# A change to a kernel

A Trainium2 kernel in raw Bass. Each change is traced through the code before it is run; then its result is given, and at the end why.

## The inputs

The reference program's inputs, by name, type and shape:

~~~text
L0_attn_x: float32 [2, 1024, 256]
L0_attn_Wq: float32 [256, 256]
L0_attn_Wk: float32 [256, 256]
L0_attn_Wv: float32 [256, 256]
L0_attn_Wo: float32 [256, 256]
L0_ffn_w_gate_up: float32 [2048, 256]
L0_ffn_w_down: float32 [256, 1024]
L1_attn_Wq: float32 [2048, 256]
L1_attn_Wk: float32 [512, 256]
L1_attn_Wv: float32 [512, 256]
L1_attn_Wo: float32 [256, 2048]
L1_attn_Wkc: float32 [32, 128]
L1_attn_Wgslc: float32 [16, 256]
L1_attn_Wgswa: float32 [16, 256]
L1_ffn_w_gate: float32 [1024, 256]
L1_ffn_w_up: float32 [1024, 256]
L1_ffn_w_down: float32 [256, 1024]
L2_attn_W_in: float32 [256, 4640]
L2_attn_b_in: float32 [4640]
L2_attn_conv_w: float32 [2560, 4]
L2_attn_conv_b: float32 [2560]
L2_attn_A_log: float32 [32]
L2_attn_D_param: float32 [32]
L2_attn_dt_bias: float32 [32]
L2_attn_norm_w: float32 [2048]
L2_attn_W_out: float32 [2048, 256]
L2_attn_b_out: float32 [256]
L2_attn_mup_vector: float32 [4640]
L2_ffn_w1: float32 [704, 256]
L2_ffn_w2: float32 [704, 256]
L2_ffn_w3: float32 [256, 704]
L3_attn_Ws: float32 [256, 32]
L3_attn_Wa: float32 [256, 32]
L3_attn_Wo: float32 [256, 256]
L3_attn_bo: float32 [256]
L3_ffn_router_w: float32 [256, 16]
L3_ffn_W1: float32 [16, 256, 512]
L3_ffn_W2: float32 [16, 512, 256]
~~~

## The kernel

This version passes the check below. Parts that the changes do not touch are left out, as marked.

~~~python
import numpy as np
from contextlib import ExitStack
import concourse.bass as bass
from concourse import mybir
F32 = mybir.dt.float32
U32 = mybir.dt.uint32
ALU = mybir.AluOpType
ACT = mybir.ActivationFunctionType
AX = mybir.AxisListType
T = 2048
NT = 16
D = 256
NEG = -1.0e30
X0, XNT0, CONST0, WA0, WF0, WK0, EX0, END = 0, 4096, 8192, 9216, 22528, 28672, 52000, 53200
class Lane:
    def __init__(self, name, sem):
        self.name, self.sem, self.count, self.seen, self.queue = name, sem, 0, {}, []
    def wait(self, tokens):
        for sem, value in tokens:
            if value > self.seen.get(id(sem), 0):
                self.seen[id(sem)] = value
                self.queue.append(lambda e, s=sem, v=value: e.wait_ge(s, v))
    def __call__(self, f, *tokens, mark=True):
# ... lines 24 to 28 left out
        self.queue.append(lambda e, s=self.sem: f(e).then_inc(s, 1))
        return (self.sem, self.count)
    def last(self):
# ... lines 32 to 40 left out
class Ring:
    def __init__(self, bufs):
        self.bufs, self.free, self.at = bufs, [[] for _ in bufs], -1
    def take(self):
        self.at = (self.at + 1) % len(self.bufs)
        return self.at, self.bufs[self.at], self.free[self.at]
    def done(self, i, *tokens):
        self.free[i] = list(flat(tokens))
class Banks:
    def __init__(self, view, n):
        self.view, self.n, self.free, self.at = view, n, [[] for _ in range(n)], 0
    def take(self, two=True):
        w = 2 if two else 1
        self.at += self.at % w
        i = self.at % self.n
        self.at = i + w
        at = slice(i, i + w)
        return at, self.view[:, i * 512:(i + w) * 512], [self.free[j] for j in range(i, i + w)]
    def done(self, at, *tokens):
        for j in range(at.start, at.stop):
            self.free[j] = list(flat(tokens))
class K:
    def __init__(self, nc, ctx, ins, outs):
        self.nc, self.ins, self.outs = nc, ins, outs
        self.A = ctx.enter_context(nc.sbuf_tensor("arena", [128, END], F32))
        self.PS = ctx.enter_context(nc.psum_tensor("ps", [128, 8, 512], F32))
# ... lines 67 to 75 left out
    def sb(self, at, *shape):
        n = int(np.prod(shape))
        assert at + n <= END
        v = self.A[:, at:at + n]
        if len(shape) == 2:
            v = v.rearrange("p (a b) -> p a b", a=shape[0])
        elif len(shape) == 3:
            v = v.rearrange("p (a b c) -> p a b c", a=shape[0], b=shape[1])
        return v
    def dma(self, name, out, in_, *tokens, lane=None):
        if name not in self.dsem:
            self.dsem[name] = [self.mk("d_" + name), 0]
        s = self.dsem[name]
        s[1] += 16
        (lane or self.sp)(lambda e, sem=s[0]: e.dma_start(out, in_).then_inc(sem, 16), *tokens, mark=False)
        return (s[0], s[1])
    def barrier(self):
        lanes = [self.pe, self.act, self.dve, self.pool]
        marks = [l.last() for l in lanes]
        for l in lanes + [self.sp]:
            l.wait(marks)
    def consts(self):
        pool, dve = self.pool, self.dve
        self.ident = self.sb(CONST0, 128)
        self.mask = self.sb(CONST0 + 128, 128)
        self.ones = self.sb(CONST0 + 256, 128)
        self.eps = self.sb(CONST0 + 384, 1)
        self.eps8 = self.sb(CONST0 + 385, 1)
        self.zero1 = self.sb(CONST0 + 386, 1)
        self.misc = CONST0 + 400
        t0 = pool(lambda e: e.memset(self.ident, 0.0))
        t1 = pool(lambda e: e.memset(self.mask, 0.0))
        pool(lambda e: e.memset(self.ones, 1.0))
        pool(lambda e: e.memset(self.eps, 1e-5))
        pool(lambda e: e.memset(self.zero1, 0.0))
        pool(lambda e: e.affine_select(out=self.ident, in_=self.ident, compare_op=ALU.not_equal, fill=1.0,
# ... lines 112 to 118 stand in the diff
        st = self.sb(WK0, 16, 6)
        mv = self.sb(WK0 + 96, 16, 2)
        sd = self.sb(WK0 + 128, 16)
        tmp = Ring([self.sb(WK0 + 256 + 256 * i, 256) for i in range(4)])
        ps = Ring([self.PS[:, i, :] for i in range(8)])
        for i in range(NT):
            t = dve(lambda e, i=i: e.bn_stats(st[:, i, :], X[:, i, :]))
            t = dve(lambda e, i=i: e.bn_aggr(mv[:, i, :], st[:, i, :]), t)
        t = act(lambda e: e.activation(sd, mv[:, :, 1], ACT.Sqrt, bias=self.eps), t)
        trs = dve(lambda e: e.reciprocal(sd, sd), t)
        tl = []
        tm = self.dve.last()
        for i0 in range(0, NT, 4):
            pend = []
            (b0, p0, f0), (b1, p1, f1) = ps.take(), ps.take()
            for i in range(i0, i0 + 4):
                if XN is None:
                    k, xn, fr = tmp.take()
                else:
                    xn, fr = XN[:, i, :], []
                t = dve(lambda e, i=i, xn=xn: e.tensor_scalar(xn, X[:, i, :], mv[:, i, 0:1], sd[:, i:i + 1],
                                                              ALU.subtract, ALU.mult), trs, tm, fr)
                for c, (p, f) in enumerate(((p0, f0), (p1, f1))):
                    t2 = pe(lambda e, p=p, xn=xn, c=c, j=i - i0: e.transpose(
                        p[:, j * 128:j * 128 + 128], xn[:, c * 128:c * 128 + 128], self.ident), t, f)
                if XN is None:
                    tmp.done(k, t2)
            a = act(lambda e, p=p0, i0=i0: e.activation(XNT[:, 0, i0 * 128:i0 * 128 + 512], p, ACT.Copy), t2)
            b = dve(lambda e, p=p1, i0=i0: e.tensor_copy(XNT[:, 1, i0 * 128:i0 * 128 + 512], p), t2)
            ps.done(b0, a)
            ps.done(b1, b)
            tl += [a, b]
        return tl
# ... lines 152 to 155 left out
    def proj(self, ps, lhsT, rhs, n, nk, *tokens):
        for k in range(nk):
            t = self.pe(lambda e, k=k, a=lhsT(k), b=rhs(k): e.matmul(ps, a, b, start=(k == 0), stop=(k == nk - 1)),
                        *tokens, mark=(k == nk - 1))
        return t
    def project_add(self, X, first, n, ring, lhsT, rhs, nk, *tokens):
        for i in range(0, n, 2):
            pi, p, pf = ring.take()
            for j in range(2):
                t = self.proj(p[:, j * 256:j * 256 + 256], lambda k: lhsT(i + j, k), rhs, 256, nk, pf, *tokens)
            x = X[:, first + i:first + i + 2, :]
            t2 = self.dve(lambda e, p=p, x=x: e.tensor_tensor(x, x, p.rearrange("p (a b) -> p a b", a=2), ALU.add), t)
            ring.done(pi, t2)
        return t
    def ffn(self, X, XNT, nf, wg, wu, wd, rows, gate, work, tw, out_scale=None):
        pe, act, dve = self.pe, self.act, self.dve
        g_r = Ring([self.PS[:, i, :] for i in (0, 1)])
        u_r = Ring([self.PS[:, i, :] for i in (2, 3)])
        d_r = Ring([self.PS[:, i, :] for i in (4, 5, 6, 7)])
        tmp = Ring([self.sb(work + 512 * i, 512) for i in range(3)])
        H = Ring([self.sb(work + 1536 + 512 * nf * i, nf, 512) for i in range(2)])
        def up(tt):
            hi, h, hf = H.take()
            done = []
            tok = slice(tt * 512, tt * 512 + 512)
            for f in range(nf):
                r = rows(f)
                gi, g, gf = g_r.take()
                ui, u, uf = u_r.take()
                tg = self.proj(g[:r, :], lambda k: wg(k, f), lambda k: XNT[:, k, tok], 512, 2, gf, tw)
                tu = self.proj(u[:r, :], lambda k: wu(k, f), lambda k: XNT[:, k, tok], 512, 2, uf, tw)
                ti, s, sf = tmp.take()
                ta = act(lambda e, s=s, g=g, r=r: e.activation(s[:r, :], g[:r, :], gate), tg, sf)
                g_r.done(gi, ta)
                td = dve(lambda e, s=s, u=u, r=r, f=f: e.tensor_tensor(h[:r, f, :], s[:r, :], u[:r, :], ALU.mult),
# ... lines 191 to 205 left out
    def attend(self, units, nh, work, score, scale, pscale, pv, rings, npt=4, after=None):
# ... lines 207 to 213 left out
        def scores(n, u, h):
# ... lines 215 to 217 left out
            si, s, sf = s_r.take(nk > 512)
            for c in range(0, nk, 512):
                w = min(512, nk - c)
                t = pe(lambda e, c=c, w=w: e.matmul(s[:, c:c + w], q, k(c, c + w), start=True, stop=True), sf, tk,
                       mark=(c + 512 >= nk))
# ... lines 223 to 246 left out
        def blocks(n, u, tp):
# ... lines 248 to 250 left out
            def tr(j):
                ti, tp_, tf = t_r.take()
# ... lines 253 to 276 left out
        rest, ready, fin = [], [], lambda: None
# ... lines 278 to 300 left out
    def layer0(self, X, XNT):
        pe, act, dve, pool = self.pe, self.act, self.dve, self.pool
        I = self.ins
# ... lines 304 to 310 left out
        tw = [self.dma("w_a", Wq, I["l0_wq"]), self.dma("w_a", Wa, I["l0_wa"]), self.dma("w_a", Wb, I["l0_wb"]),
              self.dma("w_a", Wv, I["l0_wv"]), self.dma("w_a", Wo, I["l0_wo"]), self.dma("w_a", Tq, I["l0_tq"]),
              self.dma("w_a", Tc, I["l0_tc"]), self.dma("w_a", Ts, I["l0_ts"])][-1:]
        tf = [self.dma("w_f", Wgu, I["l0_wgu"]), self.dma("w_f", Wd, I["l0_wd"])][-1:]
# ... lines 315 to 327 left out
        def make_qk(b, ht):
            free = state.get("qfree")
            done = []
            for tt in range(2):
                tok = slice(b * 1024 + tt * 512, b * 1024 + tt * 512 + 512)
                o = slice(tt * 512, tt * 512 + 512)
                W = slice(ht * 128, ht * 128 + 128)
# ... lines 335 to 402 left out
    def layer1(self, X, XNT):
        pe, act, dve, pool = self.pe, self.act, self.dve, self.pool
        I = self.ins
# ... lines 406 to 413 left out
        for dst, src in ((Wq, "l1_wq"), (Wk, "l1_wk"), (Wv, "l1_wv"), (Wo, "l1_wo"), (Tc, "l1_tc"), (Ts, "l1_ts"),
                         (Wg, "l1_wg")):
            tw = self.dma("w_a", dst, I[src])
        self.dma("w_f", Wgu, I["l1_wgu"])
        tf = self.dma("w_f", Wd, I["l1_wd"])
# ... lines 419 to 430 left out
        sg = self.sb(work, 16, 32)
# ... lines 432 to 439 left out
        scale = float(np.float32(1.0) / np.sqrt(np.float32(128.0)))
        def rotate(W, dst, b, tt, *free):
            tok = slice(b * 1024 + tt * 512, b * 1024 + tt * 512 + 512)
            o = slice(tt * 512, tt * 512 + 512)
            si, s, sf = s_r.take(False)
            t = self.proj(s[:, 0:512], W, lambda k: XNT[:, k, tok], 512, 2, sf, tw)
            ti, tm, tf_ = tmp.take()
            t1 = dve(lambda e: e.tensor_tensor(dst[:, o], s[:, 0:512], Tc[:, o], ALU.mult), t, *free)
            dve(lambda e: e.tensor_tensor(tm[0:64, :], s[64:128, 0:512], Ts[64:128, o], ALU.mult), t, tf_)
            t2 = dve(lambda e: e.tensor_tensor(tm[64:128, :], s[0:64, 0:512], Ts[0:64, o], ALU.mult), t, tf_)
# ... lines 450 to 453 left out
        def make_qk(b, g):
            free = state.get("qfree")
            done = []
            for tt in range(2):
# ... lines 458 to 461 left out
                for h in range(4):
                    c = (g * 4 + h) * 128
                    done.append(rotate(lambda k: Wq[:, k, c:c + 128], Q[:, h, :], b, tt, free))
            state[(b, g)] = done
        def make_v(b):
            for i in range(8):
                oi, o, of = t_r.take()
                tok = slice(b * 1024 + i * 128, b * 1024 + i * 128 + 128)
                t = self.proj(o, lambda k: XNT[:, k, tok], lambda k: Wv[:, k, :], 512, 2, of, tw)
                t = act(lambda e, o=o, i=i: e.activation(V[:, i, :], o, ACT.Copy), t, state.get("vfree"))
# ... lines 472 to 481 left out
        def pv(u, j, PT, t2):
# ... lines 483 to 486 left out
            t = pe(lambda e: e.matmul(o, V[:, j, g * 128:g * 128 + 128], PT, start=(j == 0), stop=(j == qt)),
                   t2, of, state["v"])
            if j == qt:
                dst = aT[:, :, qt * 128:qt * 128 + 128]
                ta = act(lambda e: e.activation(dst, o.rearrange("p (h q) -> p h q", h=4), ACT.Copy), t,
                         state.get("afree"))
# ... lines 493 to 499 left out
        def out_proj(b, g):
            t = self.project_add(X, b * 8, 8, t_r, lambda i, k: aT[:, k, i * 128:i * 128 + 128],
# ... lines 502 to 508 left out
                    lambda u, h: G[:, u[0] * 8 + u[2], u[1] * 4 + h:u[1] * 4 + h + 1], pv, (s_r, t_r), 3, after_score)
        self.barrier()
        self.ffn(X, XNT, 8, lambda k, f: Wgu[:, k, f * 128:f * 128 + 128],
                 lambda k, f: Wgu[:, k, 1024 + f * 128:1024 + f * 128 + 128], lambda k: Wd[:, k, :],
                 lambda f: 128, ACT.Silu, WK0, tf)
        self.barrier()
    def layer2(self, X, XNT):
        pe, act, dve, pool = self.pe, self.act, self.dve, self.pool
        I = self.ins
        Win = self.sb(WA0, 2, 4640)
        Wout = self.sb(WA0 + 9280, 16, 256)
        W12 = self.sb(WA0 + 13376, 2, 1408)
        W3 = self.sb(WA0 + 16192, 6, 256)
        Crep = self.sb(WA0 + 17728, 1024)
        sel = Ring([self.sb(WA0 + 18752 + 128 * i, 128) for i in range(2)])
        ident4 = self.sb(EX0, 512)
        dt = self.sb(EX0 + 512, 16, 32)
        vec = self.sb(self.misc, 204)
        mup, bin_, cw, cb, Dv, nw = (vec[:, 0:36], vec[:, 36:72], vec[:, 72:152], vec[:, 152:172], vec[:, 172:188],
                                     vec[:, 188:204])
        bm = self.sb(self.misc + 204, 36)
        dv = self.sb(self.misc + 240, 4, 32)
# ... lines 531 to 538 stand in the diff
        for i in range(NT):
            tx = pool(lambda e, i=i: e.tensor_tensor(X[:, i, :], X[:, i, :], bout, ALU.add), tw, dve.last())
        tbm = dve(lambda e: e.tensor_tensor(bm, bin_, mup, ALU.mult), tw)
        self.barrier()
# ... lines 543 to 549 stand in the diff
        CP = self.sb(WK0 + 18448, 1024)
        R = self.sb(WK0 + 19472, 2048)
        Zr = Ring([self.sb(WK0 + 21520 + 512 * i, 512) for i in range(2)])
        Bd = Ring([self.sb(WK0 + 22544 + 128 * i, 4, 32) for i in range(2)])
        Hb = Ring([self.sb(WK0 + 22800 + 256 * i, 256) for i in range(2)])
        ach = self.sb(self.misc + 368, 8)
        aR = Ring([self.PS[:, i, :] for i in (0, 1)])
        bR = Ring([self.PS[:, i, :] for i in (2, 3)])
        sR = Ring([self.PS[:, i, 0:64] for i in (4, 7)])
        yR = Ring([self.PS[:, i, :] for i in (5, 6)])
        ai, ap_, af = aR.take()
        for i in range(NT):
            t = self.proj(ap_[:, i * 32:i * 32 + 32], lambda k: XNT[:, k, i * 128:i * 128 + 128],
                          lambda k: Win[:, k, 4608:4640], 32, 2, tw)
        W = [self.sb(WK0 + 512 * i, 16, 32) for i in range(6)]
        wide = lambda r: dv[:, r:r + 1, :].broadcast_to([128, 16, 32])
        pv3 = ap_.rearrange("p (a b) -> p a b", a=16)
        t = dve(lambda e: e.tensor_tensor(W[0], pv3, wide(0), ALU.add), t)
        aR.done(ai, t)
        t = dve(lambda e: e.tensor_tensor(W[0], W[0], wide(1), ALU.mult), t)
        tv = dve(lambda e: e.tensor_tensor(W[0], W[0], wide(2), ALU.add), t)
        t = dve(lambda e: e.tensor_scalar(W[1], W[0], -1.0, None, ALU.mult), tv)
        t = dve(lambda e: e.tensor_tensor(W[1], W[0], W[1], ALU.min), t)
        te = act(lambda e: e.activation(W[2], W[1], ACT.Exp), t)
        tA = act(lambda e: e.activation(dv[:, 3, :], dv[:, 3, :], ACT.Exp), tw)
        t = dve(lambda e: e.tensor_scalar(W[3], W[2], 2.0, None, ALU.add), te)
        t = dve(lambda e: e.reciprocal(W[3], W[3]), t)
        ts = dve(lambda e: e.tensor_tensor(W[3], W[2], W[3], ALU.mult), t)
        tz = dve(lambda e: e.tensor_tensor(W[4], W[3], W[3], ALU.mult), ts)
        t = dve(lambda e: e.tensor_scalar(W[5], W[4], 2.0 / 17.0, 2.0 / 15.0, ALU.mult, ALU.add), tz)
        for n in (13, 11, 9, 7, 5, 3, 1):
            t = dve(lambda e: e.tensor_tensor(W[5], W[5], W[4], ALU.mult), t)
            t = dve(lambda e, n=n: e.tensor_scalar(W[5], W[5], 2.0 / n, None, ALU.add), t)
        t = dve(lambda e: e.tensor_tensor(W[5], W[5], W[3], ALU.mult), t)
        t2 = dve(lambda e: e.tensor_scalar(W[0], W[0], 0.0, None, ALU.max), tv)
        tdt = dve(lambda e: e.tensor_tensor(dt, W[0], W[5], ALU.add), t, t2)
        t = dve(lambda e: e.tensor_tensor(W[1], dt, wide(3), ALU.mult), tdt, tA)
        t = act(lambda e: e.activation(W[1], W[1], ACT.Exp, scale=-1.0), t)
        for j in range(4):
            bi, bp, bf = bR.take()
            for i in range(4):
                t2 = pe(lambda e, i=i, bp=bp, j=j: e.transpose(bp[0:32, i * 128:i * 128 + 128], W[1][:, j * 4 + i, :],
                                                              self.ident), t, bf)
            t3 = dve(lambda e, bp=bp, j=j: e.tensor_copy(R[0:32, j * 512:j * 512 + 512], bp[0:32, :]), t2)
            bR.done(bi, t3)
        for c in range(16):
            o = slice(c * 128, c * 128 + 128)
# ... lines 597 to 602 stand in the diff
        self.barrier()
        def raw(col, tile, slot, b, *free):
            for tt in range(2):
                tok = slice(b * 1024 + tt * 512, b * 1024 + tt * 512 + 512)
                ai, p, af = aR.take()
                t = self.proj(p, lambda k: Win[:, k, col:col + 128], lambda k: XNT[:, k, tok], 512, 2, af)
                t = act(lambda e, p=p, tt=tt: e.activation(RAW[:, slot, 3 + tt * 512:3 + tt * 512 + 512], p,
                        ACT.Identity, scale=mup[:, tile:tile + 1], bias=bm[:, tile:tile + 1]), t, *free)
# ... lines 611 to 625 stand in the diff
                t = raw(4096 + n * 128, 32 + n, s, b, rfree[s])
                rfree[s], t = conv(s, 16 + n, BC[:, n, :], t, last.get("bc"))
                tbc.append(t)
            for c in range(8):
                bi, bp, bf = bR.take()
# ... lines 631 to 790 stand in the diff
            t = dve(lambda e, n=n, w=w: e.tensor_reduce(st[:, n:n + 1], w, AX.XY, ALU.add, apply_absolute_value=True))
            pi, p, pf = ps.take()
            t = pe(lambda e, n=n, p=p: e.matmul(p[:, 0:1], self.ones, st[:, n:n + 1], start=True, stop=True), t, pf)
            t = dve(lambda e, p=p: e.tensor_scalar(st[:, 3:4], p[:, 0:1], 1.0 / 180224.0, 1e-8, ALU.mult, ALU.add), t)
            ps.done(pi, t)
            t1 = dve(lambda e: e.tensor_scalar(st[:, 4:5], st[:, 3:4], 0.5, None, ALU.mult), t)
            t2 = dve(lambda e: e.tensor_scalar(st[:, 5:6], st[:, 3:4], -0.5, None, ALU.mult), t)
            a, k = (6, 256) if n == 2 else (2, 704)
            tm = tmp[:, 0:1408] if n < 2 else self.sb(WK0 + 512, 1536)
            tm = tm.rearrange("p (a b) -> p a b", a=a)
            t = dve(lambda e, w=w, tm=tm: e.tensor_scalar(tm, w, st[:, 5:6], None, ALU.is_lt), t1, t2)
            t = dve(lambda e, w=w, tm=tm: e.scalar_tensor_tensor(w, w, st[:, 4:5], tm, ALU.is_gt, ALU.subtract), t)
        self.barrier()
        r = lambda f: 64 if f == 5 else 128
        self.ffn(X, XNT, 6, lambda k, f: W12[:, k, f * 128:f * 128 + r(f)],
                 lambda k, f: W12[:, k, 704 + f * 128:704 + f * 128 + r(f)], lambda k: W3[:, k, :],
                 r, ACT.Sigmoid, WK0, tf)
        self.barrier()
    def layer3(self, X, XNT):
        pe, act, dve, pool = self.pe, self.act, self.dve, self.pool
        I = self.ins
        Wsa = self.sb(WA0, 2, 64)
        Wo = self.sb(WA0 + 128, 2, 256)
        bo = self.sb(WA0 + 640, 256)
        Wr = self.sb(WA0 + 896, 2, 16)
        XN = self.sb(WA0 + 1024, 16, 256)
        QT, KT = self.sb(WA0 + 5120, 2048), self.sb(WA0 + 7168, 2048)
        for dst, src in ((Wsa, "l3_wsa"), (Wo, "l3_wo"), (bo, "l3_bo"), (Wr, "l3_wr")):
            tw = self.dma("w_a", dst, I[src])
        E1 = Ring([self.sb(WF0 + 2048 * i, 2, 512) for i in range(3)])
        E2 = [self.sb(WF0 + 2048 * i + 1024, 4, 256) for i in range(3)]
        te = {}
        def load(e):
            i, w1, free = E1.take()
            self.dma(f"e{i}", w1, I["l3_w1"][:, e], free)
            te[e] = (i, w1, E2[i], self.dma(f"e{i}", E2[i], I["l3_w2"][:, e], free))
        for e in range(3):
            load(e)
        self.norm(X, XNT, XN)
        for i in range(NT):
            pool(lambda e, i=i: e.tensor_tensor(X[:, i, :], X[:, i, :], bo, ALU.add), tw, dve.last())
        self.barrier()
        s_r = Banks(self.PS[:, 0:4, :].rearrange("p a b -> p (a b)"), 4)
        t_r = Ring([self.PS[:, i, :] for i in (4, 5, 6)])
        o_r = Ring([self.PS[:, 7, :]])
        LG = self.sb(WK0, 16, 16)
# ... lines 837 to 844 left out
        for i in range(NT):
            t = self.proj(o[:, i * 16:i * 16 + 16], lambda k: XNT[:, k, i * 128:i * 128 + 128], lambda k: Wr[:, k, :],
                          16, 2, of, tw)
# ... lines 848 to 851 left out
        for i in range(NT):
            t1 = dve(lambda e, i=i: e.max(M8[:, i, :], LG[:, i, :]), t)
            t2 = dve(lambda e, i=i: e.max_index(I8[:, i, :].bitcast(U32), M8[:, i, :], LG[:, i, :]), t1)
        ti = dve(lambda e: e.tensor_copy(IF, I8[:, :, 0:2].bitcast(U32)), t2)
        t = dve(lambda e: e.tensor_tensor(PR[:, :, 1], M8[:, :, 1], M8[:, :, 0], ALU.subtract), t1)
        tx = act(lambda e: e.activation(PR[:, :, 1], PR[:, :, 1], ACT.Exp), t)
        t = dve(lambda e: e.tensor_scalar(PR[:, :, 0], PR[:, :, 1], 1.0, None, ALU.add), tx)
        t = dve(lambda e: e.reciprocal(PR[:, :, 0], PR[:, :, 0]), t)
        tp = dve(lambda e: e.tensor_tensor(PR[:, :, 1], PR[:, :, 1], PR[:, :, 0], ALU.mult), t)
# ... lines 861 to 869 left out
        tq = []
        for tt in range(4):
            si, s, sf = s_r.take()
            k5 = slice(tt * 512, tt * 512 + 512)
            t = self.proj(s[0:64, 0:512], lambda k: Wsa[:, k, :], lambda k: XNT[:, k, k5], 512, 2, sf)
            t1 = act(lambda e, s=s, k5=k5: e.activation(QT[0:32, k5], s[0:32, 0:512], ACT.Copy), t)
            t2 = act(lambda e, s=s, k5=k5: e.activation(KT[0:32, k5], s[32:64, 0:512], ACT.Copy,
                                                        scale=float(np.float32(1.0 / np.sqrt(32)))), t)
# ... lines 878 to 886 left out
        def pv(u, j, PT, t2):
# ... lines 888 to 892 left out
            if j == qt:
                st = self.sb(self.misc + (qt % 2) * 32, 4, 8)
                ni, n, nf = nb.take()
                tr = dve(lambda e: e.reciprocal(st[:, 2, 0:1], st[:, 1, 0:1]), t)
# ... lines 897 to 909 left out
                tf = dve(lambda e, o=o: e.tensor_tensor(x, x, o[:, 0:256], ALU.add), td)
# ... lines 911 to 916 left out
    def experts(self, X, XNT, C, te, load, E1):
# ... lines 918 to 920 left out
        H = Ring([self.sb(WK0 + 2048 + 2048 * i, 4, 512) for i in range(3)])
        def up(e_, tt):
            i, w1, w2, tw = te[e_]
            hi, h, hf = H.take()
            tok = slice(tt * 512, tt * 512 + 512)
# ... lines 926 to 962 left out
        X = k.sb(X0, 16, 256)
        XNT = k.sb(XNT0, 2, 2048)
# ... lines 965 to 1003 left out
    lo, hi = np.arange(8), np.arange(8, 16)
# ... lines 1005 to 1034 left out
    cw = i["L2_attn_conv_w"].reshape(20, 128, 4).transpose(1, 0, 2).reshape(128, 80)
# ... lines 1036 to 1052 left out
def kernel(**inputs):
# ... lines 1054 to 1058 left out
    ins = {k: nc.dram_tensor(k, v.shape, mybir.dt.from_np(v.dtype), kind="ExternalInput").ap()
# ... lines 1060 to 1064 left out
~~~

## The check

Each version is built for the chip and then run in the instruction-level simulator with its race detector on. The run must end, and the outputs must be finite and agree with the reference within bounds. A version can fail by a data race, a semaphore race, a deadlock, NaN or inf, wrong values, a read of memory that it has not written, or a refusal by the build. The simulator fills memory that was never written with NaN and refuses most reads of bytes that still belong to an earlier tile.

## Change 1, to the kernel above

~~~diff
--- before.py
+++ after.py
@@ -112,7 +112,7 @@
                                        base=0, pattern=[[-1, 128]], channel_multiplier=1), t0)
         t = pool(lambda e: e.affine_select(out=self.mask, in_=self.mask, compare_op=ALU.is_ge, fill=NEG,
                                            base=0, pattern=[[-1, 128]], channel_multiplier=1), t1)
-        for l in (self.pe, self.act, self.dve):
+        for l in (self.pe, self.act, self.dve, self.pool):
             l.wait([t])
     def norm(self, X, XNT, XN=None):
         pe, act, dve = self.pe, self.act, self.dve
@@ -531,8 +531,6 @@
         bout = self.sb(WK0 + 20000, 256)
         for dst, src in ((Win, "l2_win"), (Wout, "l2_wout"), (vec, "l2_vec"), (dv, "l2_dt"), (bout, "l2_bout")):
             tw = self.dma("w_a", dst, I[src])
-        self.dma("w_f", W12, I["l2_w12"])
-        tf = self.dma("w_f", W3, I["l2_w3"])
         self.norm(X, XNT)
         for i in range(4):
             pool(lambda e, i=i: e.tensor_copy(ident4[:, i * 128:i * 128 + 128], self.ident))
@@ -543,7 +541,11 @@
         BC = self.sb(WK0, 4, 1024)
         BT = self.sb(WK0 + 4096, 8, 256)
         RAW = self.sb(WK0 + 6144, 2, 1032)
-        XC = self.sb(WK0 + 8208, 2, 1024)
+        XCs = [self.sb(WA0 + 13376, 2, 1024), self.sb(WK0 + 8208, 2, 1024)]
+        sqR = Ring([self.sb(WA0 + 16192 + 512 * i, 512) for i in range(2)])
+        rsR = Ring([self.sb(EX0 + 1024 + 8 * i, 8) for i in range(2)])
+        self.mhalf = self.sb(EX0 + 1048, 8)
+        pool(lambda e: e.memset(self.mhalf, -0.5))
         XD = self.sb(WK0 + 10256, 8, 256)
         LT = self.sb(WK0 + 12304, 4, 8, 128)
         Y = self.sb(WK0 + 16400, 2, 1024)
@@ -597,6 +599,9 @@
             t = dve(lambda e, o=o: e.tensor_tensor_scan(R[32:64, o], R[0:32, o], self.ones[0:32, :], 1.0, ALU.mult,
                                                         ALU.mult), t3)
         tR = dve(lambda e: e.memset(R[0:32, 0:2048:128], 0.0), t)
+        dve(lambda e: e.memset(R[64:128, :], 0.0))
+        for k in range(16):
+            dve(lambda e, k=k: e.tensor_scalar(Wout[:, k, :], Wout[:, k, :], nw[:, k:k + 1], None, ALU.mult), tw)
         for h in Hb.bufs:
             pool(lambda e, h=h: e.memset(h, 0.0))
         tpad = pool(lambda e: e.memset(RAW[:, :, 0:3], 0.0))
@@ -611,15 +616,20 @@
                 aR.done(ai, t)
             return t
         def conv(slot, ct, dst, t, *free):
-            t = dve(lambda e: e.tensor_scalar(dst, RAW[:, slot, 0:1024], cw[:, ct * 4:ct * 4 + 1], None, ALU.mult), t,
-                    *free)
+            t = pool(lambda e: e.tensor_scalar(dst, RAW[:, slot, 0:1024], cw[:, ct * 4:ct * 4 + 1], 1.0, ALU.mult,
+                                               ALU.mult), t, *free)
             for k in range(1, 4):
                 t = dve(lambda e, k=k: e.scalar_tensor_tensor(dst, RAW[:, slot, k:k + 1024],
                         cw[:, ct * 4 + k:ct * 4 + k + 1], dst, ALU.mult, ALU.add), t)
             return t, act(lambda e: e.activation(dst, dst, ACT.Silu, bias=cb[:, ct:ct + 1]), t)
+        def merge(*lists):
+            steps = [((i + 0.5) / len(l), n, f) for n, l in enumerate(lists) for i, f in enumerate(l)]
+            for _, _, f in sorted(steps, key=lambda s: (s[0], s[1])):
+                f()
         rfree = [None, None]
-        last = {}
-        for b in range(2):
+        last, S_ = {}, {}
+        sg_t = {}
+        def conv_bc(b):
             tbc = []
             for n in range(4):
                 s = n % 2
@@ -631,160 +641,223 @@
                 for n in range(2):
                     t = pe(lambda e, n=n, bp=bp, c=c: e.transpose(bp[:, n * 128:n * 128 + 128],
                            BC[:, n, c * 128:c * 128 + 128], self.ident), tbc[n], bf)
-                tbt = act(lambda e, bp=bp, c=c: e.activation(BT[:, c, :], bp[:, 0:256], ACT.Copy), t, last.get("bt"))
+                tbt = act(lambda e, bp=bp, c=c: e.activation(BT[:, c, :], bp[:, 0:256], ACT.Copy), t, last.get("bc"))
                 bR.done(bi, tbt)
-            for g in range(8):
-                gg, bt, ct = g % 4, g // 4, 2 + g // 4
+            S_["bc"], S_["bt"] = tbc, tbt
+        def conv_x(b, g):
+            XC = XCs[g % 2]
+            out = []
+            S_["xc", b, g] = tcx = []
+            def one(s):
+                tile = 2 * g + s
+                t = raw(2048 + tile * 128, 16 + tile, s, b, rfree[s])
+                S_["raw", s] = t
+            def two(s):
+                rfree[s], t = conv(s, 2 * g + s, XC[:, s, :], S_["raw", s], last.get(("xc", g % 2)))
+                tcx.append(t)
+            return [lambda: one(0), lambda: one(1), lambda: two(0), lambda: two(1)]
+        def prep(b, g, c4):
+            XC, tcx = XCs[g % 2], S_["xc", b, g]
+            gg, ct = g % 4, 2 + g // 4
+            o = slice(b * 1024 + c4 * 512, b * 1024 + c4 * 512 + 512)
+            w5 = slice(c4 * 512, c4 * 512 + 512)
+            out = []
+            def load():
                 q = slice(32 * gg, 32 * gg + 32)
                 for r in range(4):
-                    tc = self.dma("crep", Crep[32 * r:32 * r + 32, :], BC[q, ct, :], tbc[ct - 0], last.get("crep"))
-                tcx = []
+                    S_["crep"] = self.dma("crep%d" % c4, Crep[32 * r:32 * r + 32, w5], BC[q, ct, w5], S_["bc"],
+                                          last.get(("crep", c4)))
+                if c4 == 0:
+                    gi, sg, gf = sel.take()
+                    S_["sg"] = (gi, sg, pool(lambda e: e.tensor_copy(sg.rearrange("p (a b) -> p a b", a=4),
+                        self.ident[:, 32 + 4 * g:36 + 4 * g].unsqueeze(2).broadcast_to([128, 4, 32])), gf))
+            def scan(h):
+                bi, bp, bf = bR.take()
+                hh = 4 * g + h
+                t = pe(lambda e: e.matmul(bp, self.ident[:, hh:hh + 1].broadcast_to([128, 128]), R[:, o], start=True,
+                                          stop=True), bf)
+                tl = dve(lambda e: e.tensor_tensor_scan(LT[:, h, c4 * 4:c4 * 4 + 4, :].rearrange("p a b -> p (a b)"),
+                         bp, ident4, 0.0, ALU.mult, ALU.add), t, last.get(("main", c4)))
+                bR.done(bi, tl)
+                S_["tl", c4] = tl
+            def cp():
+                gi, sg, tsg = S_["sg"]
+                tc = S_["crep"]
+                bi, bp, bf = bR.take()
+                t = pe(lambda e: e.matmul(bp, sg, R[:, o], start=True, stop=True), tsg, bf)
+                sel.done(gi, t)
+                dve(lambda e: e.tensor_copy(ach[:, c4 * 4:c4 * 4 + 4], bp[:, 127:512:128]), t, last.get(("main", c4)))
+                tcp = dve(lambda e: e.tensor_tensor(CP[:, w5], Crep[:, w5], bp, ALU.mult), t, tc,
+                          last.get(("main", c4)))
+                bR.done(bi, tcp)
+                last["crep", c4] = tcp
+                S_["tcp", c4] = tcp
+            def xd(c):
+                bi, bp, bf = bR.take()
                 for s in range(2):
-                    tile = 2 * g + s
-                    t = raw(2048 + tile * 128, 16 + tile, s, b, rfree[s])
-                    rfree[s], t = conv(s, tile, XC[:, s, :], t, last.get("xc"))
-                    tcx.append(t)
-                for h in range(4):
-                    for c4 in range(2):
-                        bi, bp, bf = bR.take()
-                        hh = 4 * g + h
-                        o = slice(b * 1024 + c4 * 512, b * 1024 + c4 * 512 + 512)
-                        t = pe(lambda e, bp=bp, hh=hh, o=o: e.matmul(bp, self.ident[0:32, hh:hh + 1].broadcast_to(
-                            [32, 128]), R[0:32, o], start=True, stop=True), bf)
-                        tl = dve(lambda e, bp=bp, h=h, c4=c4: e.tensor_tensor_scan(
-                            LT[:, h, c4 * 4:c4 * 4 + 4, :].rearrange("p a b -> p (a b)"), bp, ident4, 0.0, ALU.mult,
-                            ALU.add), t, last.get("lt"))
-                        bR.done(bi, tl)
-                gi, sg, gf = sel.take()
-                tsg = pool(lambda e, g=g, sg=sg: e.tensor_copy(sg[32:64, :].rearrange("p (a b) -> p a b", a=4),
-                           self.ident[32:64, 32 + 4 * g:36 + 4 * g].unsqueeze(2).broadcast_to([32, 4, 32])), gf)
-                for c4 in range(2):
-                    bi, bp, bf = bR.take()
-                    o = slice(b * 1024 + c4 * 512, b * 1024 + c4 * 512 + 512)
-                    t = pe(lambda e, bp=bp, o=o, sg=sg: e.matmul(bp, sg[32:64, :], R[32:64, o], start=True, stop=True),
-                           tsg, bf)
-                    sel.done(gi, t)
-                    dve(lambda e, bp=bp, c4=c4: e.tensor_copy(ach[:, c4 * 4:c4 * 4 + 4], bp[:, 127:512:128]), t,
-                        last.get("h"))
-                    tcp = dve(lambda e, bp=bp, c4=c4: e.tensor_tensor(CP[:, c4 * 512:c4 * 512 + 512],
-                              Crep[:, c4 * 512:c4 * 512 + 512], bp, ALU.mult), t, tc, last.get("cp"))
-                    bR.done(bi, tcp)
-                last["crep"] = tcp
-                txd = []
-                for c in range(8):
-                    bi, bp, bf = bR.take()
+                    t = pe(lambda e, s=s: e.transpose(bp[:, s * 128:s * 128 + 128], XC[:, s, c * 128:c * 128 + 128],
+                                                      self.ident), tcx[s], bf)
+                t = dve(lambda e: e.tensor_tensor(
+                    XD[:, c, :].rearrange("p (h d) -> p h d", h=4), bp[:, 0:256].rearrange("p (h d) -> p h d", h=4),
+                    dt[:, b * 8 + c, 4 * g:4 * g + 4].unsqueeze(2).broadcast_to([128, 4, 64]), ALU.mult), t,
+                    last.get(("main", c4)))
+                bR.done(bi, t)
+                S_["txd", c] = t
+            out = [load]
+            for k in range(4):
+                out += [lambda k=k: scan(k), lambda k=k: xd(4 * c4 + k)]
+            return out + [cp]
+        def main(b, g, c4):
+            XC = XCs[g % 2]
+            bt, ct = g // 4, 2 + g // 4
+            q = slice(32 * (g % 4), 32 * (g % 4) + 32)
+            L = {}
+            def begin():
+                L["y"] = [yR.take(), yR.take()]
+                if c4 == 0:
+                    S_["h"] = None
+            def one(c):
+                o = slice(c * 128, c * 128 + 128)
+                di, bd, df = Bd.take()
+                tl, tbt = S_["tl", c4], S_["bt"]
+                tbd = dve(lambda e: e.tensor_tensor(bd, BT[:, c, 32 * g:32 * g + 32].unsqueeze(1).broadcast_to(
+                    [128, 4, 32]), LT[:, :, c, 127:128].broadcast_to([128, 4, 32]), ALU.mult), tl, tbt, df)
+                bi, bp, bf = bR.take()
+                t = pe(lambda e: e.matmul(bp[:, 0:128], BC[q, bt, o], BC[q, ct, o], start=True, stop=True), bf,
+                       S_["bc"])
+                tm = dve(lambda e: e.tensor_tensor(LT[:, :, c, :], LT[:, :, c, :],
+                         bp[:, 0:128].unsqueeze(1).broadcast_to([128, 4, 128]), ALU.mult), t, tbd)
+                bR.done(bi, tm)
+                L["tm", c] = tm
+                if c < 7:
+                    si, sp_, sf = sR.take()
+                    for h in range(4):
+                        tS = pe(lambda e, h=h: e.matmul(sp_[32 * h:32 * h + 32, :], bd[:, h, :],
+                                XD[:, c, h * 64:h * 64 + 64], start=True, stop=True), tbd, S_["txd", c], sf,
+                                mark=(h == 3))
+                    Bd.done(di, tS)
+                    L["s", c] = (si, sp_, tS)
+                else:
+                    Bd.done(di, tbd)
+            def two(c):
+                o = slice(c * 128, c * 128 + 128)
+                w = slice((c % 4) * 128, (c % 4) * 128 + 128)
+                hcur, tm, tcp = S_["h"], L["tm", c], S_["tcp", c4]
+                for s in range(2):
+                    y, yf = L["y"][s][1], L["y"][s][2]
+                    if c > 0:
+                        pe(lambda e, s=s, y=y: e.matmul(y[:, w], hcur[0][:, s * 128:s * 128 + 128], CP[:, o],
+                           start=True, stop=True, skip_group_check=True), hcur[1], tcp, yf, mark=False)
+                    for k in range(2):
+                        h = 2 * s + k
+                        t = pe(lambda e, h=h, k=k, y=y: e.matmul(y[64 * k:64 * k + 64, w],
+                               XD[:, c, h * 64:h * 64 + 64], LT[:, h, c, :], start=(c == 0), stop=True,
+                               skip_group_check=True), tm, S_["txd", c], yf, mark=(h == 3))
+                if hcur:
+                    Hb.done(hcur[2], t)
+                if c < 7:
+                    si, sp_, tS = L["s", c]
+                    hi, hn, hf = Hb.take()
+                    for h in range(4):
+                        qq, cc = slice(32 * h, 32 * h + 32), slice(64 * h, 64 * h + 64)
+                        if c == 0:
+                            th = dve(lambda e, qq=qq, cc=cc: e.tensor_copy(hn[qq, cc], sp_[qq, :]), tS, hf)
+                        else:
+                            th = dve(lambda e, qq=qq, cc=cc: e.scalar_tensor_tensor(hn[qq, cc], hcur[0][qq, cc],
+                                     ach[qq, c:c + 1], sp_[qq, :], ALU.mult, ALU.add), tS, hf, hcur[1])
+                    sR.done(si, th)
+                    S_["h"] = (hn, th, hi)
+                L["t"] = last["main", c4] = t
+            def gate(s):
+                tile = 2 * g + s
+                tok = slice(b * 1024 + c4 * 512, b * 1024 + c4 * 512 + 512)
+                ai, p, af = aR.take()
+                tz = self.proj(p, lambda k: Win[:, k, tile * 128:tile * 128 + 128], lambda k: XNT[:, k, tok], 512, 2,
+                               af)
+                zi, z, zf = Zr.take()
+                tz = act(lambda e: e.activation(z, p, ACT.Silu, scale=mup[:, tile:tile + 1], bias=bm[:, tile:tile + 1]),
+                         tz, zf)
+                aR.done(ai, tz)
+                L["z", s] = (zi, z, tz)
+            def end(s):
+                w5 = slice(c4 * 512, c4 * 512 + 512)
+                tile = 2 * g + s
+                zi, z, tz = L["z", s]
+                yi, y, _ = L["y"][s]
+                t1 = dve(lambda e: e.scalar_tensor_tensor(Y[:, s, w5], XC[:, s, w5], Dv[:, tile:tile + 1], y, ALU.mult,
+                                                          ALU.add), L["t"], last.get(("y", c4)))
+                yR.done(yi, t1)
+                t2 = dve(lambda e: e.tensor_tensor(Y[:, s, w5], Y[:, s, w5], z, ALU.mult), t1, tz)
+                Zr.done(zi, t2)
+                S_["fin", c4, s] = t2
+                last["xc", g % 2] = t1
+                if (b, g, c4, s) == (1, 6, 1, 1):
+                    self.dma("w_f", W12, I["l2_w12"], t1)
+            k = 4 * c4
+            return [begin, lambda: one(k), lambda: gate(0), lambda: one(k + 1), lambda: two(k), lambda: gate(1),
+                    lambda: one(k + 2), lambda: two(k + 1), lambda: one(k + 3), lambda: two(k + 2), lambda: two(k + 3),
+                    lambda: end(0), lambda: end(1)]
+        def final(b, g, c4):
+            w5 = slice(c4 * 512, c4 * 512 + 512)
+            L = {}
+            def square(s):
+                qi, sq, qf = sqR.take()
+                L["q", s] = (qi, sq, act(lambda e: e.activation(sq, Y[:, s, w5], ACT.Square), S_["fin", c4, s], qf))
+            def var():
+                ai, p, af = aR.take()
+                for i in range(4):
                     for s in range(2):
-                        t = pe(lambda e, s=s, bp=bp, c=c: e.transpose(bp[:, s * 128:s * 128 + 128],
-                               XC[:, s, c * 128:c * 128 + 128], self.ident), tcx[s], bf)
-                    t = dve(lambda e, bp=bp, c=c, g=g, b=b: e.tensor_tensor(
-                        XD[:, c, :].rearrange("p (h d) -> p h d", h=4), bp[:, 0:256].rearrange("p (h d) -> p h d", h=4),
-                        dt[:, b * 8 + c, 4 * g:4 * g + 4].unsqueeze(2).broadcast_to([128, 4, 64]), ALU.mult), t,
-                        last.get("xd"))
-                    bR.done(bi, t)
-                    txd.append(t)
-                hcur = None
-                tfin = []
-                for c in range(8):
-                    o = slice(c * 128, c * 128 + 128)
-                    if c % 4 == 0:
-                        yi0, y0, yf0 = yR.take()
-                        yi1, y1, yf1 = yR.take()
-                        ys = (y0, y1)
-                    di, bd, df = Bd.take()
-                    tbd = dve(lambda e, bd=bd, c=c, g=g: e.tensor_tensor(
-                        bd, BT[:, c, 32 * g:32 * g + 32].unsqueeze(1).broadcast_to([128, 4, 32]),
-                        LT[:, :, c, 127:128].broadcast_to([128, 4, 32]), ALU.mult), tl, tbt, df)
-                    bi, bp, bf = bR.take()
-                    t = pe(lambda e, bp=bp, o=o, q=q, bt=bt, ct=ct: e.matmul(bp[:, 0:128], BC[q, bt, o], BC[q, ct, o],
-                           start=True, stop=True), bf, tbc)
-                    tm = dve(lambda e, bp=bp, c=c: e.tensor_tensor(LT[:, :, c, :], LT[:, :, c, :],
-                             bp[:, 0:128].unsqueeze(1).broadcast_to([128, 4, 128]), ALU.mult), t, tbd)
-                    bR.done(bi, tm)
-                    if c < 7:
-                        si, sp_, sf = sR.take()
-                        for h in range(4):
-                            tS = pe(lambda e, h=h, sp_=sp_, bd=bd, c=c: e.matmul(sp_[32 * h:32 * h + 32, :],
-                                    bd[:, h, :], XD[:, c, h * 64:h * 64 + 64], start=True, stop=True), tbd, txd[c], sf)
-                        Bd.done(di, tS)
-                    else:
-                        Bd.done(di, tbd)
-                    w = slice((c % 4) * 128, (c % 4) * 128 + 128)
-                    for s in range(2):
-                        if c > 0:
-                            pe(lambda e, s=s, w=w, o=o, hc=hcur[0], y=ys[s]: e.matmul(y[:, w],
-                               hc[:, s * 128:s * 128 + 128], CP[:, o], start=True, stop=True,
-                               skip_group_check=True), hcur[1], tcp,
-                               (yf0, yf1)[s], mark=False)
-                        for k in range(2):
-                            h = 2 * s + k
-                            t = pe(lambda e, h=h, k=k, w=w, c=c, y=ys[s]: e.matmul(y[64 * k:64 * k + 64, w],
-                                   XD[:, c, h * 64:h * 64 + 64], LT[:, h, c, :], start=(c == 0), stop=True,
-                                   skip_group_check=True), tm, txd[c], (yf0, yf1)[s])
-                    if hcur:
-                        Hb.done(hcur[2], t)
-                    if c < 7:
-                        hi, hn, hf = Hb.take()
-                        for h in range(4):
-                            qq, cc = slice(32 * h, 32 * h + 32), slice(64 * h, 64 * h + 64)
-                            if c == 0:
-                                th = dve(lambda e, qq=qq, cc=cc, hn=hn, sp_=sp_: e.tensor_copy(hn[qq, cc], sp_[qq, :]),
-                                         tS, hf)
-                            else:
-                                th = dve(lambda e, qq=qq, cc=cc, hn=hn, sp_=sp_, ho=hcur[0], c=c:
-                                         e.scalar_tensor_tensor(hn[qq, cc], ho[qq, cc], ach[qq, c:c + 1], sp_[qq, :],
-                                                                ALU.mult, ALU.add), tS, hf, hcur[1])
-                        sR.done(si, th)
-                        hcur = (hn, th, hi)
-                    if c % 4 == 3:
-                        w5 = slice((c // 4) * 512, (c // 4) * 512 + 512)
-                        tok = slice(b * 1024 + (c // 4) * 512, b * 1024 + (c // 4) * 512 + 512)
-                        for s in range(2):
-                            tile = 2 * g + s
-                            ai, p, af = aR.take()
-                            tz = self.proj(p, lambda k: Win[:, k, tile * 128:tile * 128 + 128],
-                                           lambda k: XNT[:, k, tok], 512, 2, af)
-                            zi, z, zf = Zr.take()
-                            tz = act(lambda e, z=z, p=p, tile=tile: e.activation(z, p, ACT.Silu,
-                                     scale=mup[:, tile:tile + 1], bias=bm[:, tile:tile + 1]), tz, zf)
-                            aR.done(ai, tz)
-                            t1 = dve(lambda e, s=s, w5=w5, y=ys[s], tile=tile: e.scalar_tensor_tensor(
-                                Y[:, s, w5], XC[:, s, w5], Dv[:, tile:tile + 1], y, ALU.mult, ALU.add), t,
-                                last.get("y"))
-                            yR.done((yi0, yi1)[s], t1)
-                            t2 = dve(lambda e, s=s, w5=w5, z=z: e.tensor_tensor(Y[:, s, w5], Y[:, s, w5], z, ALU.mult),
-                                     t1, tz)
-                            Zr.done(zi, t2)
-                            tfin.append(t2)
-                last["xd"] = last["lt"] = last["cp"] = last["h"] = t
-                last["xc"] = tfin[-1]
-                for c2 in range(2):
-                    w5 = slice(c2 * 512, c2 * 512 + 512)
-                    bi, bp, bf = bR.take()
-                    for s in range(2):
-                        zi, z, zf = Zr.take()
-                        t = act(lambda e, z=z, s=s, w5=w5: e.activation(z, Y[:, s, w5], ACT.Square), tfin, zf)
-                        t = pe(lambda e, z=z, s=s, bp=bp: e.matmul(bp, self.ones, z, start=(s == 0), stop=(s == 1)), t,
-                               bf)
-                        Zr.done(zi, t)
-                    zi, z, zf = Zr.take()
-                    t = act(lambda e, z=z, bp=bp: e.activation(z, bp, ACT.Sqrt, scale=1.0 / 256.0, bias=self.eps), t,
-                            zf)
-                    bR.done(bi, t)
-                    t = dve(lambda e, z=z: e.reciprocal(z, z), t)
-                    for s in range(2):
-                        ty = dve(lambda e, z=z, s=s, w5=w5, g=g: e.scalar_tensor_tensor(
-                            Y[:, s, w5], Y[:, s, w5], nw[:, 2 * g + s:2 * g + s + 1], z, ALU.mult, ALU.mult), t)
-                    Zr.done(zi, ty)
-                t = self.project_add(X, b * 8, 8, aR, lambda i, k: Y[:, k, i * 128:i * 128 + 128],
-                                     lambda k: Wout[:, 2 * g + k, :], 2, ty)
-                last["y"] = t
-                last["bc"] = last["bt"] = t
+                        qi, sq, tq = L["q", s]
+                        t = pe(lambda e, i=i, s=s, sq=sq: e.matmul(p[:, 2 * i:2 * i + 2],
+                               sq[:, i * 128:i * 128 + 128], self.ones[:, 0:2], start=(s == 0), stop=(s == 1)), tq, af)
+                for s in range(2):
+                    sqR.done(L["q", s][0], t)
+                ri, r, rf = rsR.take()
+                t = dve(lambda e: e.tensor_scalar(r, p[:, 0:8], 1.0 / 256.0, 1e-5, ALU.mult, ALU.add), t, rf)
+                aR.done(ai, t)
+                t = pool(lambda e: e.tensor_tensor(r, r, self.mhalf, ALU.pow), t)
+                L["r"] = (ri, r, t)
+            def out(i):
+                ri, r, tr = L["r"]
+                ai, p, af = aR.take()
+                ty = [S_["fin", c4, 0], S_["fin", c4, 1]]
+                for j in range(2):
+                    c = c4 * 512 + (i + j) * 128
+                    t = self.proj(p[:, j * 256:j * 256 + 256], lambda k: Y[:, k, c:c + 128],
+                                  lambda k: Wout[:, 2 * g + k, :], 256, 2, af, ty)
+                for j in range(2):
+                    x = X[:, b * 8 + c4 * 4 + i + j, :]
+                    t2 = dve(lambda e, x=x, j=j: e.scalar_tensor_tensor(x, p[:, j * 256:j * 256 + 256],
+                             r[:, 2 * (i + j):2 * (i + j) + 1], x, ALU.mult, ALU.add), t, tr)
+                aR.done(ai, t2)
+                last["y", c4] = t
+                if i == 2:
+                    rsR.done(ri, t2)
+            return [lambda: square(0), lambda: square(1), var, lambda: out(0), lambda: out(2)]
+        halves = [(b, g, c4) for b in range(2) for g in range(8) for c4 in range(2)]
+        for n, (b, g, c4) in enumerate(halves):
+            if (g, c4) == (0, 0):
+                last["bc"] = [last.get(k) for k in (("main", 1), ("crep", 0), ("crep", 1))]
+                conv_bc(b)
+                if b == 0:
+                    merge(conv_x(b, g))
+                merge(prep(b, g, 0))
+            nxt = halves[n + 1] if n + 1 < len(halves) else None
+            lists = [main(b, g, c4)]
+            if nxt and nxt != (1, 0, 0):
+                lists.append(prep(*nxt))
+            if c4 == 0 and n + 2 < len(halves):
+                lists.append(conv_x(*halves[n + 2][:2]))
+            if n:
+                lists.append(final(*halves[n - 1]))
+            merge(*lists)
+        merge(final(*halves[-1]))
         self.barrier()
         st = self.sb(WK0, 8)
         tmp = self.sb(WK0 + 512, 1408)
         ps = Ring([self.PS[:, i, :] for i in (0, 1)])
+        tf = self.dma("w_f", W3, I["l2_w3"])
         dve.wait([tf])
-        tq = []
         for n, w in enumerate((W12[:, :, 0:704], W12[:, :, 704:1408], W3)):
             cols = 768 if n == 2 else 704
             axis = AX.XY
~~~

### Trace

1. The hunks in order.
 - `consts`: the pool lane also waits for the mask token.
 - The early `w_f` loads of W12 and W3 are removed.
 - `XC` becomes `XCs` (WA0+13376 and WK0+8208). New buffers are `sqR` (WA0+16192), `rsR` (EX0+1024) and `mhalf` (EX0+1048).
 - R rows 64..127 are zeroed and Wout is scaled by `nw`.
 - The first tap of `conv` moves to pool; `merge` is added.
 - The loop over b and g becomes `conv_bc`, `conv_x`, `prep`, `main` and `final`, each over 512-token halves. It uses banks 0/1 (aR), 2/3 (bR), 4/7 (sR), 5/6 (yR) and semaphores `d_crep0` and `d_crep1`.
 - W12 is loaded at (1,6,1,1), and W3 after the barrier. `tq = []` goes.

2. Space. W12 spans WA0+13376..16192, and XCs[0] takes 13376..15424 inside it. sqR takes 16192..17216 inside W3 (16192..17728), below Crep at 17728. rsR ends at EX0+1040, and mhalf is 1048..1056 of the 1200 columns up to END. Nothing live overlaps while the two weights are absent.

3. Does the W12 load land on a live XCs[0]? Even g uses XCs[0], and g=6 of b=1 is its last user. `conv_x(*halves[n + 2][:2])` at (1,6,0) gives g=7, which is XCs[1]; at (1,7,0), n+2 is 32 and the guard stops it. The load waits for `t1` of s=1, the last dve read. The PE transposes in `xd` precede their dve `txd`, which precedes `t1`; the act Silu precedes the transposes through `tcx[s]`. W3 is issued after `self.barrier()`, which includes sp, so the sqR readers are finished. `dve.wait([tf])` takes the full `w_f` count, covering both loads. Closed.

4. Unwritten bytes. `R[:, o]` now contracts 128 rows. Rows 0..31 come from the copies, 32..63 from sixteen scans, and 64..127 from `e.memset(R[64:128, :], 0.0)`; the barrier follows. The weights are zero outside the chosen row, so finite rows add nothing. `sg` is now written on all partitions by pool, and PE waits on `tsg`. `mhalf` is memset on pool before that same barrier, and `barrier` makes pool wait on its own mark. No NaN source appears.

5. The schedule by hand.
 - n=0: `conv_bc(0)`, `conv_x(0,0)`, `prep(0,0,0)`, then main(0,0,0) with prep(0,0,1) and conv_x(0,1).
 - n=1: main(0,0,1), prep(0,1,0), final(0,0,0).
 - n=14: conv_x(1,0) is queued.
 - n=15: `nxt` is (1,0,0), so its prep is skipped.
 - n=16: `conv_bc(1)`, then prep(1,0,0), whose `S_["xc",1,0]` exists.
 - n=31: no prep; then the last final.
 Every key read was stored by an earlier call. Since each compute token comes from an earlier appended instruction, the append order satisfies every wait and no cycle forms. DMA tokens behave likewise.

6. Late-run lambdas: `f(e)` runs later, so captured names must not move. `one`, `two`, `scan`, `xd`, `cp` and `out` capture call-local names, and loop variables are bound as defaults. In `out`, `c` changes, but `proj` evaluates `lhsT(k)` at once. Closed.

7. Do rings hand out a slot before its `done`? sR: one(k), one(k+1), two(k), one(k+2). The third take reuses the slot released in two(k). yR is taken in `begin` and released in `end`; Zr is the same within a main. Hb is released before the next take. rsR is released in out(2), before the next var. sel is released by both cp calls before that slot returns. aR and bR are taken and released inside one call. No stale free list and no shared bank.

8. Double use across halves. prep(g+1,0) writes LT, CP, XD and `ach` at c 0..3 while main(g,1) uses c 4..7. Each write waits for `last["main", 0]`. A question remains for `ach[:, 3]`: two(3) queues its dve `th` after the PE token. cp(g+1,0) waits for its own PE matmul, which waits `bf`, a bR token from dve work queued after that `th` (step 5 puts it in the next merge). Covered. The scalar read of `ach` waits `tS`; that PE token waits a `tbd` counted after the `ach` copy, so the stale-scalar hazard that the Trainium skill's "VectorE: DVE Perf Modes" page describes is met by a semaphore.

9. Crep and BC. Each `crep%d` batch adds 64 and cp waits the batch total. The next batch waits the prior `tcp`, so no batch mixes with another. For b=1, BC is rewritten behind `("main", 1)` and both crep tokens; BT's dve readers precede `tm` of c=7, which two(7) awaited. A None inside `last["bc"]` at b=0 goes to a flattening helper whose lines are left out; optional tokens are passed in printed code too.

10. conv. Pool waits the act token and the XC reader. dve tap 1 waits pool; `rfree` is the tap 3 token, so the pool read also precedes the next RAW write. GpSimd touches only SBUF here. XCs[(g+1)%2] is rewritten after `end(1)` of (g-1, c4=1), issued one merge earlier.

11. Y. final(n-1) reads one half while main(n) writes the other; main(n+1) waits `last["y", c4]`, a PE token after `var`, which awaited both squares. W5 slices agree in `end`, `square` and `out`.

12. Arithmetic. `var` gives token sums in columns 2i and 2i+1. For each i, start clears the bank's bits, and the s=1 matmul follows immediately, adding to bits just set; finished columns keep their data, as the skill's "PSUM — Partial Sum Buffer" page states. `r` is (sum/256 + 1e-5)^-0.5, the removed reciprocal of a square root. Scaling Wout row k by `nw[:, k]` equals scaling Y, and the row factor commutes with the projection. X indices b*8+c4*4+i+j cover 0..15. In `two`, the start=True state matmul precedes the two accumulating ones, unchanged.

13. Legality. `ALU.pow` as a pool tensor_tensor on fp32 SBUF operands is new. The Trainium skill does not say whether it is accepted, and no printed line refuses it. The dve `scalar_tensor_tensor` has one PSUM tensor input. Dropped `tq` is not read in the printed remainder.

14. Weighing. No race, stale slot or unwritten byte was found. The riskiest new access is the W12 load over XCs[0], closed by its wait on `t1` of (1,6,1,1). Residual doubt lies in pow on pool and the left-out token helper. The forecast is a pass.

Verdict before the run: it passes the check (chance of passing: 83 in 100).

### Result

The version passed the check.

## Why change 1 passed

A near version failed with a data race:

~~~text
RaceCondition: Serialization hazard (Pool instruction with Q7 core 4 writing SBUF partitions 64-79 then Pool instruction with Q7 core 0 writing SBUF partitions 64-79): the earlier instruction is Pool instruction #531 and engine Pool is only synchronized with Pool instructions through #530 when the current instruction issues; two Q7 cores both reading, or both writing, the same 16 SBUF partitions at the same time can corrupt data and hang the Pool engine (seen on trn2 hardware). Make the Pool engine wait for the earlier instruction's completion before it issues the current one.
Earlier instruction:
[cut]
~~~

From that version to this one:

~~~diff
--- before.py
+++ after.py
@@ -113,5 +113,5 @@
         t = pool(lambda e: e.affine_select(out=self.mask, in_=self.mask, compare_op=ALU.is_ge, fill=NEG,
                                            base=0, pattern=[[-1, 128]], channel_multiplier=1), t1)
-        for l in (self.pe, self.act, self.dve):
+        for l in (self.pe, self.act, self.dve, self.pool):
             l.wait([t])
     def norm(self, X, XNT, XN=None):
@@ -600,5 +600,5 @@
                                                         ALU.mult), t3)
         tR = dve(lambda e: e.memset(R[0:32, 0:2048:128], 0.0), t)
-        pool(lambda e: e.memset(R[64:128, :], 0.0))
+        dve(lambda e: e.memset(R[64:128, :], 0.0))
         for k in range(16):
             dve(lambda e, k=k: e.tensor_scalar(Wout[:, k, :], Wout[:, k, :], nw[:, k:k + 1], None, ALU.mult), tw)
~~~

The rule comes from the message: two Q7 cores must not write the same 16 SBUF partitions unless Pool waits for the earlier instruction. By the settled counting, cores run from the operand's start partition, so a Pool write to `R[64:128, :]` puts core 0 on partitions 64-79, where a write from partition 0 uses core 4.

The place that could break is the added clearing of R. The near version had `pool(lambda e: e.memset(R[64:128, :], 0.0))`. The last printed Pool instruction before it is `pool(lambda e: e.memset(self.mhalf, -0.5))`, across all partitions and after `self.barrier()`. It is likely #531, with the barrier covering Pool through #530; the message does not name the pair. R and `mhalf` share no bytes: the clash is of cores on partitions. The other line that differs, the Pool wait in `consts`, does not bear on this clash: the printed Pool instructions there all start at partition 0, and they come before that barrier.

This version issues `dve(lambda e: e.memset(R[64:128, :], 0.0))`. VectorE has no Q7 cores, and the barrier after it orders R's readers. The other printed Pool work of `layer2` after `mhalf` (the Hb and RAW memsets, tap 0 of `conv`, the copy to `sg`, pow) starts at partition 0, so each core keeps its partitions. The old `sg[32:64, :]` copies started at 32, behind a barrier in which Pool waits on its own mark.

The trace in hindsight. The forecast was right. One detail of step 1 is false: `conv_bc` and `conv_x` cover all 1024 tokens of a `b`, and only `prep`, `main` and `final` work on 512-token halves; nothing later rests on it. The decisive place is named in step 4, which quotes `e.memset(R[64:128, :], 0.0)` but tests only for unwritten bytes. It notes that the barrier makes Pool wait on its own mark, and the trace never compares start partitions of neighbouring Pool instructions, so the "no race" of step 14 lacks that check. Steps 3 and 7 to 11 close the buffer reuse soundly. Step 9 leaned on the left-out flattening helper for None tokens, and step 13 on the builder accepting `ALU.pow` on Pool; the pass settles both for build and simulator. A chip run is not run.

To carry over. When a change adds or moves a GpSimd instruction whose operand starts at a partition other than 0, compare its core-to-partition map with earlier GpSimd instructions not yet waited for, even where they share no bytes.
